# A change to a kernel

A Trainium2 kernel in raw Bass. Each change is traced through the code before it is run; then its result is given, and at the end why.

## The inputs

The reference program's inputs, by name, type and shape:

~~~text
x: float32 [8, 512, 256]
cond_1024: float32 [8, 256]
L0_cond_router_W: float32 [512, 8]
L0_cond_router_bias: float32 [8]
L0_cond_w1: float32 [256, 512]
L0_cond_w3: float32 [256, 512]
L0_cond_w2: float32 [512, 256]
L0_cond_W1e: float32 [8, 256, 256]
L0_cond_W2e: float32 [8, 256, 256]
L1_cond_Wxz: float32 [256, 256]
L1_cond_bxz: float32 [256]
L1_cond_Whz: float32 [256, 256]
L1_cond_bhz: float32 [256]
L1_cond_Wxr: float32 [256, 256]
L1_cond_bxr: float32 [256]
L1_cond_Whr: float32 [256, 256]
L1_cond_bhr: float32 [256]
L1_cond_Wxh: float32 [256, 256]
L1_cond_bxh: float32 [256]
L1_cond_Whh: float32 [256, 256]
L1_cond_bhh: float32 [256]
L1_cond_Whq: float32 [256, 256]
L1_cond_bhq: float32 [256]
~~~

## The kernel

This version passes the check below. Parts that the changes do not touch are left out, as marked.

~~~python
import concourse.bass as bass
from concourse import mybir
from contextlib import ExitStack
def moe_then_gru(nc, x, cond, router_w, router_b, w1, w3, w2, we1, we2,
                 wxz, bxz, whz, bhz, wxr, bxr, whr, bhr, wxh, bxh, whh, bhh, whq, bhq, out):
    F32 = mybir.dt.float32
    ALU = mybir.AluOpType
    ACT = mybir.ActivationFunctionType
    AX = mybir.AxisListType
    B, T, C = x.shape
    P = 128
    TS = P // B
    NT = T // TS
    KC = C // P
    HS = w1.shape[1]
    NE = we1.shape[0]
    HE = we1.shape[2]
    NSH = HS // P
    NUP = NSH + NE
    NDN = 1 + NE
    NG = 4
    GW = C // NG
    Q = 32
    NI = GW // Q
    GATES = 3
    RW = GATES * GW
    TOP_K = 2
    SHARE = 1.0 / (1 + TOP_K)
    HALF = TS // 2
    ctx = ExitStack()
    with ctx:
        def sb(name, shape):
            return ctx.enter_context(nc.sbuf_tensor(name, shape, F32))
        def sem(name):
            return ctx.enter_context(nc.semaphore(name))
        x_all = sb("x_all", [P, NT, C])
        xT_all = sb("xT_all", [P, NT, KC, P])
        cond_tok = sb("cond_tok", [P, C])
        condT = sb("condT", [P, KC, P])
        rw_sb = sb("rw_sb", [P, 2 * KC, NE])
        rbias = sb("rbias", [P, NE])
        w1_sb = sb("w1_sb", [P, KC, HS])
        w3_sb = sb("w3_sb", [P, KC, HS])
        w2_sb = sb("w2_sb", [P, NSH, C])
        we1_sb = sb("we1_sb", [P, NE, KC, HE])
        we2_sb = sb("we2_sb", [P, NE, HE // P, C])
        raw = [sb(f"raw{i}", [P, KC, C]) for i in range(7)]
        ordered = {r: sb(f"ordered{r}", [P, KC, C]) for r in (1, 3, 5, 6)}
# ... lines 49 to 51 left out
        bias_x = sb("bias_x", [P, NG, GATES, GW])
        bias_h = sb("bias_h", [P, NG, GATES, GW])
        bias_q = sb("bias_q", [P, C])
        ident = sb("ident", [P, P])
        zeros = sb("zeros", [P, P])
        rank = sb("rank", [P, NE])
        logits = sb("logits", [P, NT, NE])
        rbase = sb("rbase", [P, NE])
        score = sb("score", [P, NT, NE])
        sel = sb("sel", [P, NT, NE])
        hit = sb("hit", [P, NT, NE])
        first = sb("first", [P, NT, NE])
        mask = sb("mask", [P, NT, NE])
        gates_all = sb("gates_all", [P, NT, NE])
        best = sb("best", [P, NT])
        den = sb("den", [P, NT])
        rden = sb("rden", [P, NT])
        okay = sb("okay", [P, NT])
        xT_cur = sb("xT_cur", [P, KC, P])
        x_cur = sb("x_cur", [P, C])
        gates_cur = sb("gates_cur", [P, NE])
        sig = sb("sig", [P, NSH, P])
        hid = sb("hid", [P, NUP, 2 * P])
# ... lines 75 to 79 left out
        h0_rows = sb("h0_rows", [P, NI, Q])
# ... lines 81 to 89 left out
        h0T = sb("h0T", [P, NI, Q])
        hist = sb("hist", [P, TS, NI, B])
# ... lines 92 to 95 left out
        bank = [ctx.enter_context(nc.psum_tensor(f"bank{i}", [P, 512], F32)) for i in range(8)]
        r_ps, zc_ps = bank[0], bank[1]
        up_ps = bank[2:5]
        dn_ps = bank[5:7]
        misc = bank[7]
        tr_ps = bank[2:6]
        by_token = nc.dram_tensor("gate_inputs_by_token", [P, NG, RW], F32, kind="Internal").ap()
        ld_x = sem("ld_x")
        ld_router = sem("ld_router")
        ld_gru = sem("ld_gru")
        ld_bias = sem("ld_bias")
        ld_w13 = sem("ld_w13")
        ld_w2 = sem("ld_w2")
        ld_we1 = sem("ld_we1")
        ld_we2 = sem("ld_we2")
        ident0 = sem("ident0")
        ident_ready = sem("ident_ready")
        consts_ready = sem("consts_ready")
        ordered_done = sem("ordered_done")
        tr_done = sem("tr_done")
        tr_act = sem("tr_act")
        tr_dve = sem("tr_dve")
        logits_done = sem("logits_done")
        logits_ready = sem("logits_ready")
        score_ready = sem("score_ready")
        gates_ready = sem("gates_ready")
        dve_setup = sem("dve_setup")
        bias_ready = sem("bias_ready")
        xT_loaded = sem("xT_loaded")
        xg_loaded = sem("xg_loaded")
# ... lines 126 to 140 left out
        bits_set = sem("bits_set")
        seeded_r = sem("seeded_r")
        seeded_zc = sem("seeded_zc")
        hT_ready = sem("hT_ready")
# ... lines 145 to 154 left out
        cand_done = sem("cand_done")
        yst_ready = sem("yst_ready")
        y_done = sem("y_done")
        x_res_loaded = sem("x_res_loaded")
        y_bias_done = sem("y_bias_done")
        y_ready = sem("y_ready")
        out_stored = sem("out_stored")
        XG = NT * KC // 4
        WORDER = [(0, "x", 0), (2, "x", 1), (4, "x", 2), (1, "h", 0), (3, "h", 1), (5, "h", 2), (6, "q", 0)]
        WSCALE = {"x": [1.0, 1.0, 1.0], "h": [0.5, 0.5, 0.25], "q": [0.5]}
        WGROUPS = [(r, kind, gate, k) for r, kind, gate in WORDER for k in range(KC)]
        NTR = XG + 1 + len(WGROUPS)
        gru_w = [wxr, whr, wxz, whz, wxh, whh, whq]
        gate_bx = [bxr, bxz, bxh]
        gate_bh = [bhr, bhz, bhh]
        LDX, LDR, LDG = 16 * B, 16 * (2 + B), 16 * (7 + NG)
        LDB = 16 * (2 * GATES * 1 + 1)
        def evacuate(m):
            src = tr_ps[m % 4]
            if m < XG:
                n = 4 // KC
                return xT_all[:, m * n:(m + 1) * n, :, :].rearrange("p n k t -> p (n k t)"), src[:, 0:512], 1.0
            if m == XG:
                return condT[:, :, :].rearrange("p k t -> p (k t)"), src[:, 0:C], 1.0
            _, kind, gate, k = WGROUPS[m - XG - 1]
            s = WSCALE[kind][gate]
            if kind == "x":
                return wxT[:, k, :, gate, :], src[:, 0:C].rearrange("p (j n) -> p j n", j=NG), s
            if kind == "h":
                return whT[:, gate, k, :], src[:, 0:C], s
            return wqT[:, k, :], src[:, 0:C], s
        XP_STEP = 2
        Y_STEP = XP_STEP + KC * GATES
        UNITS = [~0, 0, ~1, 1, ~2, 2, ~3, 3] + list(range(NSH, NE))
        UP_MM = 2 * KC
# ... lines 190 to 207 left out
        def stages(n):
            return 0 <= n < NT, n + 2 < NT, 0 <= n + 1 < NT, 0 <= n - 1 < NT
        def iterations(eng, body):
            for n in (-2, -1, 0, 1):
                body(n, *stages(n), n + 3 < NT)
            with eng.Fori(2, NT - 3) as i:
                body(i, True, True, True, True, True)
            for n in range(NT - 3, NT + 1):
                body(n, *stages(n), n + 3 < NT)
        def above(n, least):
            return n >= least if isinstance(n, int) else True
        block = ctx.enter_context(nc.Block())
        @block.sync
        def _(sp):
            for b in range(B):
                sp.dma_start(x_all[b * TS:(b + 1) * TS, :, :],
                             x[b, :, :].rearrange("(n t) c -> t n c", t=TS)).then_inc(ld_x, 16)
            sp.dma_start(rw_sb[:, :, :], router_w.rearrange("(k p) e -> p k e", p=P)).then_inc(ld_router, 16)
            sp.dma_start(rbias[:, :], router_b.rearrange("(a e) -> a e", a=1).to_broadcast([P, NE])).then_inc(ld_router, 16)
            for b in range(B):
                sp.dma_start(cond_tok[b * TS:(b + 1) * TS, :],
                             cond[b:b + 1, :].to_broadcast([TS, C])).then_inc(ld_router, 16)
            for r in range(7):
                sp.dma_start(raw[r][:, :, :], gru_w[r].rearrange("(o p) c -> p o c", p=P)).then_inc(ld_gru, 16)
            sp.wait_ge(consts_ready, 1)
            for j in range(NG):
                sp.dma_start(h0_rows[Q * j:Q * j + B, :, :], cond[:, GW * j:GW * (j + 1)].rearrange("b (i q) -> b i q", i=NI)).then_inc(ld_gru, 16)
            sp.dma_start(w1_sb[:, :, :], w1.rearrange("(k p) h -> p k h", p=P)).then_inc(ld_w13, 16)
            sp.dma_start(w3_sb[:, :, :], w3.rearrange("(k p) h -> p k h", p=P)).then_inc(ld_w13, 16)
            sp.dma_start(we1_sb[:, :, :, :], we1.rearrange("e (k p) h -> p e k h", p=P)).then_inc(ld_we1, 16)
            sp.dma_start(w2_sb[:, :, :], w2.rearrange("(k p) c -> p k c", p=P)).then_inc(ld_w2, 16)
            sp.dma_start(we2_sb[:, :, :, :], we2.rearrange("e (k p) c -> p e k c", p=P)).then_inc(ld_we2, 16)
            for gate in range(GATES):
                for dst, src in ((bias_x, gate_bx[gate]), (bias_h, gate_bh[gate])):
                    sp.dma_start(dst[:, :, gate, :], src.rearrange("(a j n) -> a j n", a=1, j=NG)
                                 .to_broadcast([P, NG, GW])).then_inc(ld_bias, 16)
            sp.dma_start(bias_q[:, :], bhq.rearrange("(a c) -> a c", a=1).to_broadcast([P, C])).then_inc(ld_bias, 16)
            sp.wait_ge(tr_act, 1)
            sp.dma_start(xT_cur[:, :, :], xT_all[:, 0, :, :]).then_inc(xT_loaded, 16)
            def gate_rows(half, done):
                for j in range(NG):
                    src = by_token[:, j, :].rearrange("(b t) c -> b t c", b=B)[:, half * HALF:(half + 1) * HALF, :]
                    sp.dma_start(xs[Q * j:Q * j + B, half * HALF:(half + 1) * HALF, :], src).then_inc(done, 16)
            def body(n, scan, moe, proj, outs, more):
                if moe:
                    if above(n, -1):
                        sp.wait_ge(acc_done, NDN * (n + 2))
                    sp.wait_ge(gates_ready, 1)
                    sp.dma_start(x_cur[:, :], x_all[:, bass.ds(n + 2, 1), :].rearrange("p a c -> p (a c)")).then_inc(xg_loaded, 16)
                    sp.dma_start(gates_cur[:, :], gates_all[:, bass.ds(n + 2, 1), :].rearrange("p a c -> p (a c)")).then_inc(xg_loaded, 16)
                if proj:
                    sp.wait_ge(acc_done, NDN * (n + 2))
                    sp.dma_start(x_all[:, bass.ds(n + 1, 1), :].rearrange("p a c -> p (a c)"), x1_cur[:, :]).then_inc(x1_stored, 16)
                if outs:
                    if above(n, 2):
                        sp.wait_ge(y_ready, n - 1)
                    if not proj:
                        sp.wait_ge(x1_stored, 16 * n)
                    sp.dma_start(x_res[:, :], x_all[:, bass.ds(n - 1, 1), :].rearrange("p a c -> p (a c)")).then_inc(x_res_loaded, 16)
                if proj:
                    sp.wait_ge(xp_ready, GATES * (n + 2))
                    sp.dma_start(by_token, xproj[:, :, :]).then_inc(xp_stored, 16)
                    sp.wait_ge(xp_stored, 16 * (n + 2))
                    gate_rows(0, xs_first)
                if outs:
                    sp.wait_ge(y_ready, n)
                    sp.dma_start(out_tile(n - 1), y_out[:, :]).then_inc(out_stored, 16)
                if more:
                    sp.wait_ge(up_done, NUP * (n + 3))
                    sp.dma_start(xT_cur[:, :, :], xT_all[:, bass.ds(n + 3, 1), :, :].rearrange("p a k t -> p (a k) t")).then_inc(xT_loaded, 16)
                if proj:
                    if scan:
                        sp.wait_ge(seeded_zc, TS * (n + 1))
                    gate_rows(1, xs_second)
            def out_tile(n):
                return out[:, bass.ds(n * TS, TS), :]
# ... lines 284 to 286 left out
        def _(pool):
            pool.memset(h0_rows[:, :, :], 0.0).then_inc(ident0, 1)
            pool.memset(ident[:, :], 0.0).then_inc(ident0, 1)
            pool.wait_ge(ident0, 2)
            pool.affine_select(out=ident[:, :], in_=ident[:, :], compare_op=ALU.not_equal, fill=1.0, base=0,
                               pattern=[[-1, P]], channel_multiplier=1).then_inc(ident_ready, 1)
            for e in range(NE):
                pool.memset(rank[:, e:e + 1], float(NE - e)).then_inc(ident0, 1)
            pool.memset(zeros[:, :], 0.0).then_inc(ident0, 1)
            pool.memset(xs[:, :, :], 0.0).then_inc(ident0, 1)
            pool.wait_ge(ident0, 2 + NE + 2)
            pool.drain().then_inc(consts_ready, 1)
            pool.wait_ge(ld_gru, LDG)
            for r, w in ordered.items():
                for o in range(KC):
                    pool.tensor_copy(w[:, o, :].rearrange("p (i j c) -> p i j c", i=NI, j=NG),
                                     raw[r][:, o, :].rearrange("p (j i c) -> p i j c", j=NG, i=NI)).then_inc(ordered_done, 1)
        @block.scalar
        def _(act):
            for m in range(0, NTR, 2):
                act.wait_ge(tr_done, m + 1)
                dst, src, s = evacuate(m)
                act.activation(dst, src, ACT.Copy, scale=s).then_inc(tr_act, 1)
            act.wait_ge(logits_ready, 1)
            act.activation(score[:, :, :], logits[:, :, :], ACT.Sigmoid).then_inc(score_ready, 1)
            def consume_up(n, place):
                u, ps = UNITS[place], up_ps[place % len(up_ps)]
                act.wait_ge(up_done, NUP * (n + 2) + place + 1)
                if u < 0:
                    act.activation(sig[:, ~u, :], ps[:, 0:P], ACT.Tanh, scale=0.5).then_inc(sig_done, 1)
                else:
                    act.activation(hid[:, NSH + u, :], ps[:, 0:2 * P], ACT.Gelu).then_inc(gelu_ready, 1)
            def seed(n, s, ps, cols, used, done):
                if isinstance(n, int) and n == 0 and s == 0:
                    act.wait_ge(bits_set, 2)
                    act.wait_ge(consts_ready, 1)
                else:
                    act.wait_ge(used, TS * n + s)
                act.activation(ps[:, 0:cols.stop - cols.start], xs[:, s, cols], ACT.Copy).then_inc(done, 1)
            def seed_r(n, s):
                seed(n, s, r_ps, slice(0, GW), tr_ready, seeded_r)
            def seed_zc(n, s):
                seed(n, s, zc_ps, slice(GW, RW), th_ready, seeded_zc)
            def body(n, scan, moe, proj, outs, more):
                for s in range(TS):
                    after = (n, s + 1) if s + 1 < TS and scan else (n + 1, 0) if s + 1 == TS and proj else None
                    if scan:
                        act.wait_ge(r_done, TS * n + s + 1)
                        act.activation(t_r[:, :, :].rearrange("p i q -> p (i q)"), r_ps[:, 0:GW], ACT.Tanh, scale=0.5).then_inc(tr_ready, 1)
                    if after:
                        seed_r(*after)
                    if scan:
                        act.wait_ge(z_done, TS * n + s + 1)
                        act.activation(t_z[:, :, :].rearrange("p i q -> p (i q)"), zc_ps[:, 0:GW], ACT.Tanh, scale=0.5).then_inc(tz_ready, 1)
                    if outs and s == 0:
                        act.wait_ge(hT_ready, NI * (TS * n + 1))
                        if above(n, 2):
                            act.wait_ge(y_done, n - 1)
                        act.activation(yst[:, :, :].rearrange("p i (b t) -> p i b t", b=B),
                                       hist[:, :, :, :].rearrange("p t i b -> p i b t"), ACT.Copy).then_inc(yst_ready, 1)
                    if moe:
                        for u in ACT_GAP1.get(s, []):
                            consume_up(n, u)
                    if scan:
                        act.wait_ge(c_done, TS * n + s + 1)
                        act.activation(t_h[:, :, :].rearrange("p i q -> p (i q)"), zc_ps[:, GW:2 * GW], ACT.Tanh).then_inc(th_ready, 1)
                    if after:
                        seed_zc(*after)
                    if moe:
                        for u in ACT_GAP2.get(s, []):
                            consume_up(n, u)
                    if scan and s == HALF - 2:
                        act.wait_ge(xs_second, 16 * NG * (n + 1))
                    if proj and s == TS - 2:
                        act.wait_ge(xs_first, 16 * NG * (n + 2))
                    if proj and s == XP_STEP - 1:
                        act.wait_ge(x1T_done, n + 2)
                        act.activation(x1T[:, :, :].rearrange("p k t -> p (k t)"), misc[:, 0:C], ACT.Copy)\
                           .then_inc(x1T_ready, 1)
            iterations(act, body)
        @block.vector
        def _(dve):
            chain = [0]
            def link(ins):
                chain[0] += 1
                ins.then_inc(dve_setup, 1)
                dve.wait_ge(dve_setup, chain[0])
            for m in range(1, NTR, 2):
                dve.wait_ge(tr_done, m + 1)
                dst, src, s = evacuate(m)
                dve.tensor_scalar(dst, src, s, None, ALU.mult).then_inc(tr_dve, 1)
            dve.wait_ge(ld_router, LDR)
            dve.wait_ge(consts_ready, 1)
            dve.wait_ge(logits_done, 1)
            over_tiles = lambda a: a.rearrange("p (a e) -> p a e", a=1).to_broadcast([P, NT, NE])
            over_experts = lambda a: a.rearrange("p (n a) -> p n a", a=1).to_broadcast([P, NT, NE])
            link(dve.tensor_copy(rbase[:, :], misc[:, NT * NE:(NT + 1) * NE]))
            dve.tensor_tensor(logits[:, :, :], misc[:, 0:NT * NE].rearrange("p (n e) -> p n e", e=NE),
                              over_tiles(rbase[:, :]), ALU.add).then_inc(logits_ready, 1)
            dve.wait_ge(score_ready, 1)
            link(dve.tensor_tensor(sel[:, :, :], score[:, :, :], over_tiles(rbias[:, :]), ALU.add))
            for k in range(TOP_K):
                link(dve.tensor_reduce(best[:, :], sel[:, :, :], AX.X, ALU.max))
                link(dve.tensor_tensor(hit[:, :, :], sel[:, :, :], over_experts(best[:, :]), ALU.is_equal))
                link(dve.tensor_tensor(hit[:, :, :], hit[:, :, :], over_tiles(rank[:, :]), ALU.mult))
# ... lines 392 to 395 left out
                    link(dve.scalar_tensor_tensor(sel[:, :, :], first[:, :, :], -1e30, sel[:, :, :], ALU.mult, ALU.add))
                else:
                    link(dve.tensor_tensor(mask[:, :, :], mask[:, :, :], first[:, :, :], ALU.add))
            link(dve.tensor_tensor(score[:, :, :], score[:, :, :], mask[:, :, :], ALU.mult))
            link(dve.tensor_reduce(den[:, :], score[:, :, :], AX.X, ALU.add))
            link(dve.tensor_scalar(okay[:, :], den[:, :], 1e-9, None, ALU.is_gt))
            link(dve.tensor_scalar(rden[:, :], den[:, :], 1e-9, None, ALU.add))
            link(dve.reciprocal(rden[:, :], rden[:, :]))
            link(dve.scalar_tensor_tensor(rden[:, :], rden[:, :], SHARE, okay[:, :], ALU.mult, ALU.mult))
            link(dve.tensor_scalar(okay[:, :], okay[:, :], -SHARE / TOP_K, SHARE / TOP_K, ALU.mult, ALU.add))
            link(dve.tensor_tensor(score[:, :, :], score[:, :, :], over_experts(rden[:, :]), ALU.mult))
            link(dve.tensor_tensor(mask[:, :, :], mask[:, :, :], over_experts(okay[:, :]), ALU.mult))
            dve.tensor_tensor(gates_all[:, :, :], score[:, :, :], mask[:, :, :], ALU.add).then_inc(gates_ready, 1)
            dve.wait_ge(ld_bias, LDB)
            dve.tensor_tensor(bias_x[:, :, :, :], bias_x[:, :, :, :], bias_h[:, :, :, :], ALU.add).then_inc(bias_ready, 1)
            dve.wait_ge(ld_gru, LDG)
            link(dve.transpose(h0T[:, :, :].rearrange("p i q -> p (i q)"), h0_rows[:, :, :].rearrange("p i q -> p (i q)")))
            for i in range(NI):
                dve.tensor_scalar(hist[:, TS - 1, i, :], h0T[:, i, 0:B], 2.0, None, ALU.mult).then_inc(hT_ready, 1)
            def shared_hidden(n, u, second):
                ps = up_ps[UNITS.index(~u) % len(up_ps)]
                if not second:
                    dve.wait_ge(sig_done, NSH * (n + 2) + u + 1)
                    dve.scalar_tensor_tensor(hid[:, u, P:2 * P], sig[:, u, :], 1.0, ps[:, 0:P], ALU.add, ALU.mult)\
                       .then_inc(silu_done, 1)
                else:
                    dve.wait_ge(silu_done, NSH * (n + 2) + u + 1)
                    dve.tensor_tensor(hid[:, u, 0:P], hid[:, u, P:2 * P], ps[:, P:2 * P], ALU.mult).then_inc(shared_ready, 1)
            def accumulate(n, g):
                ps = dn_ps[g % 2]
                dve.wait_ge(dn_done, NDN * (n + 2) + g + 1)
                if g == 0:
                    dve.wait_ge(xg_loaded, 32 * (n + 3))
                    if above(n, -1):
                        dve.wait_ge(acc_done, NDN * (n + 2))
                    dve.scalar_tensor_tensor(acc[:, :], ps[:, 0:C], 0.5 * SHARE, x_cur[:, :], ALU.mult, ALU.add)\
                       .then_inc(acc_done, 1)
                    return
                dve.wait_ge(acc_done, NDN * (n + 2) + g)
                if g == NDN - 1 and above(n, -1):
                    dve.wait_ge(x1T_done, n + 2)
                    dve.wait_ge(x1_stored, 16 * (n + 2))
                dve.scalar_tensor_tensor((x1_cur if g == NDN - 1 else acc)[:, :], ps[:, 0:C], gates_cur[:, g - 1:g],
                                         acc[:, :], ALU.mult, ALU.add).then_inc(acc_done, 1)
# ... lines 440 to 453 left out
            def finish_out(n):
                dve.wait_ge(y_done, n)
                if above(n, 2):
                    dve.wait_ge(y_ready, n - 1)
                dve.tensor_tensor(y_bias[:, :], misc[:, 0:C], bias_q[:, :], ALU.add).then_inc(y_bias_done, 1)
            def add_x1(n):
                dve.wait_ge(y_bias_done, n)
                dve.wait_ge(x_res_loaded, 16 * n)
                if above(n, 2):
                    dve.wait_ge(out_stored, 16 * (n - 1))
                dve.tensor_tensor(y_out[:, :], y_bias[:, :], x_res[:, :], ALU.add).then_inc(y_ready, 1)
            def body(n, scan, moe, proj, outs, more):
                for s in range(TS):
                    old, new = hist[:, (s - 1) % TS, :, :], hist[:, s, :, :]
                    g = NI * (TS * n + s)
                    if scan:
                        dve.wait_ge(tr_ready, TS * n + s + 1)
                        for i in range(NI):
                            dve.transpose(t_rT[:, i, :], t_r[:, i, :]).then_inc(trT_done, 1)
                        for i in range(NI):
                            dve.wait_ge(trT_done, g + i + 1)
                            dve.scalar_tensor_tensor(rhT[:, i, :], t_rT[:, i, 0:B], 1.0, old[:, i, :], ALU.add, ALU.mult)\
                               .then_inc(rhT_ready, 1)
                        dve.wait_ge(tz_ready, TS * n + s + 1)
                        dve.transpose(t_zT[:, :, :].rearrange("p i q -> p (i q)"), t_z[:, :, :].rearrange("p i q -> p (i q)"))\
                           .then_inc(tzT_done, 1)
                        dve.wait_ge(tzT_done, TS * n + s + 1)
                        dve.scalar_tensor_tensor(zsT[:, :, :], t_zT[:, :, 0:B], 1.0, old, ALU.add, ALU.mult)
                    if outs and s == Y_STEP + NI:
                        add_x1(n)
                    if moe:
                        for u, second in SILU_GAP1.get(s, []):
                            shared_hidden(n, u, second)
                    if moe and s in ADD_GAP1:
                        accumulate(n, ADD_GAP1[s])
                    if scan:
                        dve.wait_ge(th_ready, TS * n + s + 1)
                        for i in range(NI):
                            dve.transpose(t_hT[:, i, :], t_h[:, i, :]).then_inc(thT_done, 1)
                        for i in range(NI):
                            dve.wait_ge(thT_done, g + i + 1)
                            dve.scalar_tensor_tensor(candT[:, i, :], t_zT[:, i, 0:B], -1.0, t_hT[:, i, 0:B], ALU.add, ALU.mult)\
                               .then_inc(cand_done, 1)
                        for i in range(NI):
                            dve.wait_ge(cand_done, g + i + 1)
                            dve.scalar_tensor_tensor(new[:, i, :], zsT[:, i, :], 0.5, candT[:, i, :], ALU.mult, ALU.subtract)\
                               .then_inc(hT_ready, 1)
                    if s == 0 and proj:
                        accumulate(n - 1, NDN - 1)
                    if proj and s >= XP_STEP and (s - XP_STEP) % 2 == 1 and s < Y_STEP:
                        add_bias(n, (s - XP_STEP) // 2)
                    if moe:
                        for u, second in SILU_GAP2.get(s, []):
                            shared_hidden(n, u, second)
                    if outs and s == Y_STEP + NI - 1:
                        finish_out(n)
                    if moe and s in ADD_GAP2:
                        accumulate(n, ADD_GAP2[s])
            iterations(dve, body)
        @block.tensor
        def _(pe):
            pe.wait_ge(ident_ready, 1)
            pe.wait_ge(consts_ready, 1)
            for p in (r_ps, zc_ps):
                pe.matmul(p[:, 0:2 * GW], zeros[:, :], zeros[:, 0:2 * GW], start=True, stop=True).then_inc(bits_set, 1)
            def transposes(m):
                if m >= 4:
                    pe.wait_ge(tr_act if m % 2 == 0 else tr_dve, (m - 4) // 2 + 1)
                dst = tr_ps[m % 4]
                if m < XG:
                    blocks = [x_all[:, (4 * m + i) // KC, ((4 * m + i) % KC) * P:((4 * m + i) % KC + 1) * P] for i in range(4)]
                elif m == XG:
                    blocks = [cond_tok[:, k * P:(k + 1) * P] for k in range(KC)]
                else:
                    r, kind, gate, k = WGROUPS[m - XG - 1]
                    blocks = [(raw[r] if kind == "x" else ordered[r])[:, o, k * P:(k + 1) * P] for o in range(KC)]
                for i, blk in enumerate(blocks):
                    last = pe.transpose(dst[:, i * P:(i + 1) * P], blk, ident[:, :])
                last.then_inc(tr_done, 1)
            pe.wait_ge(ld_x, LDX)
            for m in range(XG):
                transposes(m)
            pe.wait_ge(ld_router, LDR)
            transposes(XG)
            pe.wait_ge(ld_gru, LDG)
            pe.wait_ge(ordered_done, len(ordered) * KC)
            for m in range(XG + 1, NTR):
                transposes(m)
            pe.wait_ge(tr_act, XG // 2 + 1)
            pe.wait_ge(tr_dve, XG // 2)
            for k in range(KC):
                pe.matmul(misc[:, NT * NE:(NT + 1) * NE], condT[:, k, :], rw_sb[:, KC + k, :], start=(k == 0), stop=(k == KC - 1))
            for n in range(NT):
                for k in range(KC):
                    last = pe.matmul(misc[:, n * NE:(n + 1) * NE], xT_all[:, n, k, :], rw_sb[:, k, :],
                                     start=(k == 0), stop=(k == KC - 1))
            last.then_inc(logits_done, 1)
            pe.wait_ge(tr_act, (NTR + 1) // 2)
            pe.wait_ge(tr_dve, NTR // 2)
            def up(n, m):
                place, half, k = m // UP_MM, m % UP_MM // KC, m % KC
                u, ring = UNITS[place], len(up_ps)
                if m % UP_MM == 0:
                    if place == 0:
                        pe.wait_ge(xT_loaded, 16 * (n + 3))
                    if place >= ring:
                        before = UNITS[place - ring]
                        if before < 0:
                            pe.wait_ge(shared_ready, NSH * (n + 2) + ~before + 1)
                        else:
                            pe.wait_ge(gelu_ready, NE * (n + 2) + before + 1)
                    elif above(n, -1):
                        pe.wait_ge(gelu_ready, NE * (n + 1) + UNITS[place - ring] + 1)
                if u < 0:
                    w = (w1_sb, w3_sb)[half][:, k, ~u * P:(~u + 1) * P]
                else:
                    w = we1_sb[:, u, k, half * P:(half + 1) * P]
                last = pe.matmul(up_ps[place % ring][:, half * P:(half + 1) * P], w, xT_cur[:, k, :],
                                 start=(k == 0), stop=(k == KC - 1))
                if m % UP_MM == UP_MM - 1:
                    last.then_inc(up_done, 1)
            def down_shared(n, u):
                if u == 0:
                    if above(n, -1):
                        pe.wait_ge(acc_done, NDN * (n + 2))
                pe.wait_ge(shared_ready, NSH * (n + 2) + u + 1)
                last = pe.matmul(dn_ps[0][:, 0:C], hid[:, u, 0:P], w2_sb[:, u, :], start=(u == 0), stop=(u == NSH - 1))
                if u == NSH - 1:
                    last.then_inc(dn_done, 1)
            def down(n, e, k):
                if k == 0:
                    pe.wait_ge(gelu_ready, NE * (n + 2) + e + 1)
                    if e > 0:
                        pe.wait_ge(acc_done, NDN * (n + 2) + e)
                last = pe.matmul(dn_ps[(1 + e) % 2][:, 0:C], hid[:, NSH + e, k * P:(k + 1) * P], we2_sb[:, e, k, :],
                                 start=(k == 0), stop=(k == HE // P - 1))
                if k == HE // P - 1:
                    last.then_inc(dn_done, 1)
            def transpose_x1(n):
                pe.wait_ge(acc_done, NDN * (n + 2))
                if above(n, 2):
                    pe.wait_ge(y_bias_done, n - 1)
                elif above(n, 0):
                    pe.wait_ge(xp_ready, GATES * (n + 1))
                else:
                    pe.wait_ge(logits_ready, 1)
                for k in range(KC):
                    last = pe.transpose(misc[:, k * P:(k + 1) * P], x1_cur[:, k * P:(k + 1) * P], ident[:, :])
                last.then_inc(x1T_done, 1)
            def project(n, q, k):
                if k == 0:
                    if q == 0:
                        pe.wait_ge(x1T_ready, n + 2)
                    if q > 0 or above(n, 0):
                        pe.wait_ge(xp_ready, GATES * (n + 1) + q)
                last = pe.matmul(misc[:, 0:C], x1T[:, k, :],
                                 wxT[:, k, :, :, :].rearrange("p j g c -> p (j g c)")[:, q * C:(q + 1) * C],
                                 start=(k == 0), stop=(k == KC - 1))
                if k == KC - 1:
                    last.then_inc(xp_done, 1)
            def output(n, i, proj):
                if i == 0:
                    pe.wait_ge(yst_ready, n)
                    if proj:
                        pe.wait_ge(xp_ready, GATES * (n + 2))
                    else:
                        pe.wait_ge(y_bias_done, n - 1)
                last = pe.matmul(misc[:, 0:C], yst[:, i, :], wqT[:, i, :], start=(i == 0), stop=(i == NI - 1))
                if i == NI - 1:
                    last.then_inc(y_done, 1)
            def gate_product(ps, col, gate, lhsT, i):
                for j in range(NG):
                    last = pe.matmul(ps[Q * j:Q * j + B, col:col + GW], lhsT[:, i, :],
                                     whT[:, gate, i, j * GW:(j + 1) * GW], start=False, stop=(i == NI - 1),
                                     tile_position=(0, Q * j), skip_group_check=True)
                return last
            def body(n, scan, moe, proj, outs, more):
                for s in range(TS):
                    hT = hist[:, (s - 1) % TS, :, :]
                    g = NI * (TS * n + s)
                    if scan:
                        for i in range(NI):
                            pe.wait_ge(hT_ready, g + i + 1)
                            if i == 0:
                                pe.wait_ge(seeded_r, TS * n + s + 1)
                            last = gate_product(r_ps, 0, 0, hT, i)
                        last.then_inc(r_done, 1)
                        pe.wait_ge(seeded_zc, TS * n + s + 1)
                        for i in range(NI):
                            last = gate_product(zc_ps, 0, 1, hT, i)
                        last.then_inc(z_done, 1)
                    if proj and s == XP_STEP - 1:
                        transpose_x1(n)
                    if proj and XP_STEP <= s < Y_STEP:
                        project(n, (s - XP_STEP) // 2, (s - XP_STEP) % 2)
                    if outs and Y_STEP <= s < Y_STEP + NI:
                        output(n, s - Y_STEP, proj)
                    if moe:
                        for m in UP_GAP1.get(s, []):
                            up(n, m)
                        for e, k in DN_GAP1.get(s, []):
                            down_shared(n, k) if e == "shared" else down(n, e, k)
                    if scan:
                        for i in range(NI):
                            pe.wait_ge(rhT_ready, g + i + 1)
                            if i == 0:
                                pe.wait_ge(tz_ready, TS * n + s + 1)
                            last = gate_product(zc_ps, GW, 2, rhT, i)
                        last.then_inc(c_done, 1)
                    if moe:
                        for m in UP_GAP2.get(s, []):
                            up(n, m)
                        for e, k in DN_GAP2.get(s, []):
                            down_shared(n, k) if e == "shared" else down(n, e, k)
            pe.wait_ge(ld_w13, 32)
            pe.wait_ge(ld_we1, 16)
            pe.wait_ge(ld_w2, 16)
            pe.wait_ge(ld_we2, 16)
            iterations(pe, body)
_INS = ['x', 'cond_1024', 'L0_cond_router_W', 'L0_cond_router_bias', 'L0_cond_w1', 'L0_cond_w3', 'L0_cond_w2',
        'L0_cond_W1e', 'L0_cond_W2e', 'L1_cond_Wxz', 'L1_cond_bxz', 'L1_cond_Whz', 'L1_cond_bhz', 'L1_cond_Wxr',
        'L1_cond_bxr', 'L1_cond_Whr', 'L1_cond_bhr', 'L1_cond_Wxh', 'L1_cond_bxh', 'L1_cond_Whh', 'L1_cond_bhh',
        'L1_cond_Whq', 'L1_cond_bhq']
def kernel(**inputs):
# ... lines 678 to 682 left out
    for name in _INS:
        a = np.ascontiguousarray(inputs[name])
        arrays[f"in_{name}"] = a
        args.append(nc.dram_tensor(f"in_{name}", a.shape, mybir.dt.from_np(a.dtype), kind="ExternalInput").ap())
    args.append(nc.dram_tensor("out_0", arrays["in_x"].shape, mybir.dt.float32, kind="ExternalOutput").ap())
# ... lines 688 to 691 left out
~~~

## The check

Each version is built for the chip and then run in the instruction-level simulator with its race detector on. The run must end, and the outputs must be finite and agree with the reference within bounds. A version can fail by a data race, a semaphore race, a deadlock, NaN or inf, wrong values, a read of memory that it has not written, or a refusal by the build. The simulator fills memory that was never written with NaN and refuses most reads of bytes that still belong to an earlier tile. The race detector takes semaphore waits and drains, with what follows from them, as order. Queue order serves between TensorE's matmuls and transposes, except in the row-tile case below; on another engine it does not order a compute instruction's write after an earlier compute instruction's read, whatever the distance. It also counts as data races, when nothing orders them, two engines on one PSUM bank and 32-partition quadrant, reads included; two matmuls from different row tiles of one tiling mode into one bank and quadrant; and two Pool instructions in which different Q7 cores both read or both write the same 16 partitions, the cores being counted from each operand's start partition. A wait on an engine's compute instruction covers its earlier compute instructions. Most reads of SBUF or PSUM bytes last written under another tensor's name are refused, padding included.

## Change 1, to the kernel above

~~~diff
--- before.py
+++ after.py
@@ -38,6 +38,7 @@
         cond_tok = sb("cond_tok", [P, C])
         condT = sb("condT", [P, KC, P])
         rw_sb = sb("rw_sb", [P, 2 * KC, NE])
+        rw_wide = sb("rw_wide", [P, KC, Q])
         rbias = sb("rbias", [P, NE])
         w1_sb = sb("w1_sb", [P, KC, HS])
         w3_sb = sb("w3_sb", [P, KC, HS])
@@ -98,7 +99,8 @@
         up_ps = bank[2:5]
         dn_ps = bank[5:7]
         misc = bank[7]
-        tr_ps = bank[2:6]
+        tr_ps = bank[0:4]
+        lg_ps = bank[4:6]
         by_token = nc.dram_tensor("gate_inputs_by_token", [P, NG, RW], F32, kind="Internal").ap()
         ld_x = sem("ld_x")
         ld_router = sem("ld_router")
@@ -115,6 +117,10 @@
         tr_done = sem("tr_done")
         tr_act = sem("tr_act")
         tr_dve = sem("tr_dve")
+        rw_zeroed = sem("rw_zeroed")
+        rw_ready = sem("rw_ready")
+        lg_done = sem("lg_done")
+        lgT_ready = sem("lgT_ready")
         logits_done = sem("logits_done")
         logits_ready = sem("logits_ready")
         score_ready = sem("score_ready")
@@ -155,15 +161,18 @@
         cand_done = sem("cand_done")
         yst_ready = sem("yst_ready")
         y_done = sem("y_done")
+        kept_busy = sem("kept_busy")
         x_res_loaded = sem("x_res_loaded")
         y_bias_done = sem("y_bias_done")
         y_ready = sem("y_ready")
         out_stored = sem("out_stored")
         XG = NT * KC // 4
+        TG = NT // (2 * NG)
         WORDER = [(0, "x", 0), (2, "x", 1), (4, "x", 2), (1, "h", 0), (3, "h", 1), (5, "h", 2), (6, "q", 0)]
         WSCALE = {"x": [1.0, 1.0, 1.0], "h": [0.5, 0.5, 0.25], "q": [0.5]}
         WGROUPS = [(r, kind, gate, k) for r, kind, gate in WORDER for k in range(KC)]
         NTR = XG + 1 + len(WGROUPS)
+        LG_AFTER = XG + GATES * KC
         gru_w = [wxr, whr, wxz, whz, wxh, whh, whq]
         gate_bx = [bxr, bxz, bxh]
         gate_bh = [bhr, bhz, bhh]
@@ -219,9 +228,10 @@
         block = ctx.enter_context(nc.Block())
         @block.sync
         def _(sp):
-            for b in range(B):
-                sp.dma_start(x_all[b * TS:(b + 1) * TS, :, :],
-                             x[b, :, :].rearrange("(n t) c -> t n c", t=TS)).then_inc(ld_x, 16)
+            for h in range(2):
+                for b in range(B):
+                    sp.dma_start(x_all[b * TS:(b + 1) * TS, h * NT // 2:(h + 1) * NT // 2, :],
+                                 x[b, h * T // 2:(h + 1) * T // 2, :].rearrange("(n t) c -> t n c", t=TS)).then_inc(ld_x, 16)
             sp.dma_start(rw_sb[:, :, :], router_w.rearrange("(k p) e -> p k e", p=P)).then_inc(ld_router, 16)
             sp.dma_start(rbias[:, :], router_b.rearrange("(a e) -> a e", a=1).to_broadcast([P, NE])).then_inc(ld_router, 16)
             for b in range(B):
@@ -235,13 +245,13 @@
             sp.dma_start(w1_sb[:, :, :], w1.rearrange("(k p) h -> p k h", p=P)).then_inc(ld_w13, 16)
             sp.dma_start(w3_sb[:, :, :], w3.rearrange("(k p) h -> p k h", p=P)).then_inc(ld_w13, 16)
             sp.dma_start(we1_sb[:, :, :, :], we1.rearrange("e (k p) h -> p e k h", p=P)).then_inc(ld_we1, 16)
-            sp.dma_start(w2_sb[:, :, :], w2.rearrange("(k p) c -> p k c", p=P)).then_inc(ld_w2, 16)
-            sp.dma_start(we2_sb[:, :, :, :], we2.rearrange("e (k p) c -> p e k c", p=P)).then_inc(ld_we2, 16)
             for gate in range(GATES):
                 for dst, src in ((bias_x, gate_bx[gate]), (bias_h, gate_bh[gate])):
                     sp.dma_start(dst[:, :, gate, :], src.rearrange("(a j n) -> a j n", a=1, j=NG)
                                  .to_broadcast([P, NG, GW])).then_inc(ld_bias, 16)
             sp.dma_start(bias_q[:, :], bhq.rearrange("(a c) -> a c", a=1).to_broadcast([P, C])).then_inc(ld_bias, 16)
+            sp.dma_start(w2_sb[:, :, :], w2.rearrange("(k p) c -> p k c", p=P)).then_inc(ld_w2, 16)
+            sp.dma_start(we2_sb[:, :, :, :], we2.rearrange("e (k p) c -> p e k c", p=P)).then_inc(ld_we2, 16)
             sp.wait_ge(tr_act, 1)
             sp.dma_start(xT_cur[:, :, :], xT_all[:, 0, :, :]).then_inc(xT_loaded, 16)
             def gate_rows(half, done):
@@ -252,8 +262,8 @@
                 if moe:
                     if above(n, -1):
                         sp.wait_ge(acc_done, NDN * (n + 2))
+                    sp.dma_start(x_cur[:, :], x_all[:, bass.ds(n + 2, 1), :].rearrange("p a c -> p (a c)")).then_inc(xg_loaded, 16)
                     sp.wait_ge(gates_ready, 1)
-                    sp.dma_start(x_cur[:, :], x_all[:, bass.ds(n + 2, 1), :].rearrange("p a c -> p (a c)")).then_inc(xg_loaded, 16)
                     sp.dma_start(gates_cur[:, :], gates_all[:, bass.ds(n + 2, 1), :].rearrange("p a c -> p (a c)")).then_inc(xg_loaded, 16)
                 if proj:
                     sp.wait_ge(acc_done, NDN * (n + 2))
@@ -303,10 +313,15 @@
                                      raw[r][:, o, :].rearrange("p (j i c) -> p i j c", j=NG, i=NI)).then_inc(ordered_done, 1)
         @block.scalar
         def _(act):
+            def copy_logits(eng, h):
+                eng.wait_ge(lg_done, h + 1)
+                eng.activation(hid[:, 2 * h:2 * h + 2, :].rearrange("p u t -> p (u t)"), lg_ps[h][:, :], ACT.Copy).then_inc(lgT_ready, 1)
             for m in range(0, NTR, 2):
                 act.wait_ge(tr_done, m + 1)
                 dst, src, s = evacuate(m)
                 act.activation(dst, src, ACT.Copy, scale=s).then_inc(tr_act, 1)
+                if m == XG:
+                    copy_logits(act, 0)
             act.wait_ge(logits_ready, 1)
             act.activation(score[:, :, :], logits[:, :, :], ACT.Sigmoid).then_inc(score_ready, 1)
             def consume_up(n, place):
@@ -371,21 +386,34 @@
                 chain[0] += 1
                 ins.then_inc(dve_setup, 1)
                 dve.wait_ge(dve_setup, chain[0])
+            dve.memset(rw_wide[:, :, :], 0.0).then_inc(rw_zeroed, 1)
+            over_tiles = lambda a: a.rearrange("p (a e) -> p a e", a=1).to_broadcast([P, NT, NE])
+            over_experts = lambda a: a.rearrange("p (n a) -> p n a", a=1).to_broadcast([P, NT, NE])
             for m in range(1, NTR, 2):
                 dve.wait_ge(tr_done, m + 1)
                 dst, src, s = evacuate(m)
                 dve.tensor_scalar(dst, src, s, None, ALU.mult).then_inc(tr_dve, 1)
-            dve.wait_ge(ld_router, LDR)
-            dve.wait_ge(consts_ready, 1)
-            dve.wait_ge(logits_done, 1)
-            over_tiles = lambda a: a.rearrange("p (a e) -> p a e", a=1).to_broadcast([P, NT, NE])
-            over_experts = lambda a: a.rearrange("p (n a) -> p n a", a=1).to_broadcast([P, NT, NE])
-            link(dve.tensor_copy(rbase[:, :], misc[:, NT * NE:(NT + 1) * NE]))
-            dve.tensor_tensor(logits[:, :, :], misc[:, 0:NT * NE].rearrange("p (n e) -> p n e", e=NE),
-                              over_tiles(rbase[:, :]), ALU.add).then_inc(logits_ready, 1)
-            dve.wait_ge(score_ready, 1)
-            link(dve.tensor_tensor(sel[:, :, :], score[:, :, :], over_tiles(rbias[:, :]), ALU.add))
-            for k in range(TOP_K):
+                if m == XG - 1:
+                    dve.wait_ge(ld_router, LDR)
+                    dve.wait_ge(rw_zeroed, 1)
+                    for k in range(KC):
+                        dve.tensor_copy(rw_wide[:, k, 0:NE], rw_sb[:, k, :]).then_inc(rw_ready, 1)
+                    dve.wait_ge(lg_done, 2)
+                    dve.tensor_copy(hid[:, 2:4, :].rearrange("p u t -> p (u t)"), lg_ps[1][:, :]).then_inc(lgT_ready, 1)
+                if m == LG_AFTER - 1:
+                    dve.wait_ge(logits_done, 1)
+                    link(dve.tensor_copy(rbase[:, :], misc[:, NT * NE:(NT + 1) * NE]))
+                    dve.tensor_tensor(logits[:, :, :], misc[:, 0:NT * NE].rearrange("p (n e) -> p n e", e=NE),
+                                      over_tiles(rbase[:, :]), ALU.add).then_inc(logits_ready, 1)
+            dve.wait_ge(ld_gru, LDG)
+            link(dve.transpose(h0T[:, :, :].rearrange("p i q -> p (i q)"), h0_rows[:, :, :].rearrange("p i q -> p (i q)")))
+            for i in range(NI):
+                dve.tensor_scalar(hist[:, TS - 1, i, :], h0T[:, i, 0:B], 2.0, None, ALU.mult).then_inc(hT_ready, 1)
+            def choose(k):
+                if k == 0:
+                    dve.wait_ge(consts_ready, 1)
+                    dve.wait_ge(score_ready, 1)
+                    link(dve.tensor_tensor(sel[:, :, :], score[:, :, :], over_tiles(rbias[:, :]), ALU.add))
                 link(dve.tensor_reduce(best[:, :], sel[:, :, :], AX.X, ALU.max))
                 link(dve.tensor_tensor(hit[:, :, :], sel[:, :, :], over_experts(best[:, :]), ALU.is_equal))
                 link(dve.tensor_tensor(hit[:, :, :], hit[:, :, :], over_tiles(rank[:, :]), ALU.mult))
@@ -396,22 +424,21 @@
                     link(dve.scalar_tensor_tensor(sel[:, :, :], first[:, :, :], -1e30, sel[:, :, :], ALU.mult, ALU.add))
                 else:
                     link(dve.tensor_tensor(mask[:, :, :], mask[:, :, :], first[:, :, :], ALU.add))
-            link(dve.tensor_tensor(score[:, :, :], score[:, :, :], mask[:, :, :], ALU.mult))
-            link(dve.tensor_reduce(den[:, :], score[:, :, :], AX.X, ALU.add))
-            link(dve.tensor_scalar(okay[:, :], den[:, :], 1e-9, None, ALU.is_gt))
-            link(dve.tensor_scalar(rden[:, :], den[:, :], 1e-9, None, ALU.add))
-            link(dve.reciprocal(rden[:, :], rden[:, :]))
-            link(dve.scalar_tensor_tensor(rden[:, :], rden[:, :], SHARE, okay[:, :], ALU.mult, ALU.mult))
-            link(dve.tensor_scalar(okay[:, :], okay[:, :], -SHARE / TOP_K, SHARE / TOP_K, ALU.mult, ALU.add))
-            link(dve.tensor_tensor(score[:, :, :], score[:, :, :], over_experts(rden[:, :]), ALU.mult))
-            link(dve.tensor_tensor(mask[:, :, :], mask[:, :, :], over_experts(okay[:, :]), ALU.mult))
-            dve.tensor_tensor(gates_all[:, :, :], score[:, :, :], mask[:, :, :], ALU.add).then_inc(gates_ready, 1)
-            dve.wait_ge(ld_bias, LDB)
-            dve.tensor_tensor(bias_x[:, :, :, :], bias_x[:, :, :, :], bias_h[:, :, :, :], ALU.add).then_inc(bias_ready, 1)
-            dve.wait_ge(ld_gru, LDG)
-            link(dve.transpose(h0T[:, :, :].rearrange("p i q -> p (i q)"), h0_rows[:, :, :].rearrange("p i q -> p (i q)")))
-            for i in range(NI):
-                dve.tensor_scalar(hist[:, TS - 1, i, :], h0T[:, i, 0:B], 2.0, None, ALU.mult).then_inc(hT_ready, 1)
+            def make_gates():
+                link(dve.tensor_tensor(score[:, :, :], score[:, :, :], mask[:, :, :], ALU.mult))
+                link(dve.tensor_reduce(den[:, :], score[:, :, :], AX.X, ALU.add))
+                link(dve.tensor_scalar(okay[:, :], den[:, :], 1e-9, None, ALU.is_gt))
+                link(dve.tensor_scalar(rden[:, :], den[:, :], 1e-9, None, ALU.add))
+                link(dve.reciprocal(rden[:, :], rden[:, :]))
+                link(dve.scalar_tensor_tensor(rden[:, :], rden[:, :], SHARE, okay[:, :], ALU.mult, ALU.mult))
+                link(dve.tensor_scalar(okay[:, :], okay[:, :], -SHARE / TOP_K, SHARE / TOP_K, ALU.mult, ALU.add))
+                link(dve.tensor_tensor(score[:, :, :], score[:, :, :], over_experts(rden[:, :]), ALU.mult))
+                link(dve.tensor_tensor(mask[:, :, :], mask[:, :, :], over_experts(okay[:, :]), ALU.mult))
+                dve.tensor_tensor(gates_all[:, :, :], score[:, :, :], mask[:, :, :], ALU.add).then_inc(gates_ready, 1)
+            def gate_biases():
+                dve.wait_ge(ld_bias, LDB)
+                dve.tensor_tensor(bias_x[:, :, :, :], bias_x[:, :, :, :], bias_h[:, :, :, :], ALU.add).then_inc(bias_ready, 1)
+            SETUP = {1: lambda: choose(0), 3: lambda: choose(1), 6: make_gates, 15: gate_biases}
             def shared_hidden(n, u, second):
                 ps = up_ps[UNITS.index(~u) % len(up_ps)]
                 if not second:
@@ -509,13 +536,13 @@
                         finish_out(n)
                     if moe and s in ADD_GAP2:
                         accumulate(n, ADD_GAP2[s])
+                    if isinstance(n, int) and n == -2 and s in SETUP:
+                        SETUP[s]()
             iterations(dve, body)
         @block.tensor
         def _(pe):
             pe.wait_ge(ident_ready, 1)
             pe.wait_ge(consts_ready, 1)
-            for p in (r_ps, zc_ps):
-                pe.matmul(p[:, 0:2 * GW], zeros[:, :], zeros[:, 0:2 * GW], start=True, stop=True).then_inc(bits_set, 1)
             def transposes(m):
                 if m >= 4:
                     pe.wait_ge(tr_act if m % 2 == 0 else tr_dve, (m - 4) // 2 + 1)
@@ -530,32 +557,51 @@
                 for i, blk in enumerate(blocks):
                     last = pe.transpose(dst[:, i * P:(i + 1) * P], blk, ident[:, :])
                 last.then_inc(tr_done, 1)
-            pe.wait_ge(ld_x, LDX)
-            for m in range(XG):
-                transposes(m)
+            for h in range(2):
+                pe.wait_ge(ld_x, LDX * (h + 1))
+                for m in range(h * XG // 2, (h + 1) * XG // 2):
+                    transposes(m)
             pe.wait_ge(ld_router, LDR)
             transposes(XG)
-            pe.wait_ge(ld_gru, LDG)
-            pe.wait_ge(ordered_done, len(ordered) * KC)
-            for m in range(XG + 1, NTR):
-                transposes(m)
+            pe.wait_ge(rw_ready, KC)
             pe.wait_ge(tr_act, XG // 2 + 1)
             pe.wait_ge(tr_dve, XG // 2)
+            for h in range(2):
+                for k in range(KC):
+                    for j in range(NG):
+                        first_tile = (h * NG + j) * TG
+                        last = pe.matmul(lg_ps[h][Q * j:Q * (j + 1), :], rw_wide[:, k, :],
+                                         xT_all[:, first_tile:first_tile + TG, k, :],
+                                         start=(k == 0), stop=(k == KC - 1), tile_position=(0, Q * j), skip_group_check=True)
+                last.then_inc(lg_done, 1)
+            pe.wait_ge(ld_gru, LDG)
+            for m in range(XG + 1, LG_AFTER + 1):
+                transposes(m)
             for k in range(KC):
                 pe.matmul(misc[:, NT * NE:(NT + 1) * NE], condT[:, k, :], rw_sb[:, KC + k, :], start=(k == 0), stop=(k == KC - 1))
-            for n in range(NT):
-                for k in range(KC):
-                    last = pe.matmul(misc[:, n * NE:(n + 1) * NE], xT_all[:, n, k, :], rw_sb[:, k, :],
-                                     start=(k == 0), stop=(k == KC - 1))
+            for h in range(2):
+                pe.wait_ge(lgT_ready, h + 1)
+                for i in range(TG):
+                    last = pe.matmul(misc[:, 0:NT * NE].rearrange("p (h j i e) -> p h i j e", h=2, j=NG, i=TG)[:, h, i, :, :],
+                                     hid[:, 2 * h:2 * h + 2, :].rearrange("p u t -> p (u t)")[:, i * P:(i + 1) * P],
+                                     ident[:, :].rearrange("p (j q) -> p j q", j=NG)[:, :, 0:NE], start=True, stop=True)
             last.then_inc(logits_done, 1)
+            pe.wait_ge(ordered_done, len(ordered) * KC)
+            for m in range(LG_AFTER + 1, NTR):
+                transposes(m)
             pe.wait_ge(tr_act, (NTR + 1) // 2)
             pe.wait_ge(tr_dve, NTR // 2)
+            for p in (r_ps, zc_ps):
+                pe.matmul(p[:, 0:2 * GW], zeros[:, :], zeros[:, 0:2 * GW], start=True, stop=True).then_inc(bits_set, 1)
             def up(n, m):
                 place, half, k = m // UP_MM, m % UP_MM // KC, m % KC
                 u, ring = UNITS[place], len(up_ps)
                 if m % UP_MM == 0:
                     if place == 0:
                         pe.wait_ge(xT_loaded, 16 * (n + 3))
+                        if isinstance(n, int) and n == -2:
+                            pe.wait_ge(ld_w13, 32)
+                            pe.wait_ge(ld_we1, 16)
                     if place >= ring:
                         before = UNITS[place - ring]
                         if before < 0:
@@ -576,6 +622,9 @@
                 if u == 0:
                     if above(n, -1):
                         pe.wait_ge(acc_done, NDN * (n + 2))
+                    else:
+                        pe.wait_ge(ld_w2, 16)
+                        pe.wait_ge(ld_we2, 16)
                 pe.wait_ge(shared_ready, NSH * (n + 2) + u + 1)
                 last = pe.matmul(dn_ps[0][:, 0:C], hid[:, u, 0:P], w2_sb[:, u, :], start=(u == 0), stop=(u == NSH - 1))
                 if u == NSH - 1:
@@ -627,6 +676,9 @@
                                      whT[:, gate, i, j * GW:(j + 1) * GW], start=False, stop=(i == NI - 1),
                                      tile_position=(0, Q * j), skip_group_check=True)
                 return last
+            def keep_busy(count):
+                for _ in range(count):
+                    pe.matmul(up_ps[0][:, 0:2 * P], zeros[:, :], w1_sb[:, 0, 0:2 * P], start=True, stop=True).then_inc(kept_busy, 1)
             def body(n, scan, moe, proj, outs, more):
                 for s in range(TS):
                     hT = hist[:, (s - 1) % TS, :, :]
@@ -653,6 +705,8 @@
                             up(n, m)
                         for e, k in DN_GAP1.get(s, []):
                             down_shared(n, k) if e == "shared" else down(n, e, k)
+                    elif scan:
+                        keep_busy(1)
                     if scan:
                         for i in range(NI):
                             pe.wait_ge(rhT_ready, g + i + 1)
@@ -665,10 +719,8 @@
                             up(n, m)
                         for e, k in DN_GAP2.get(s, []):
                             down_shared(n, k) if e == "shared" else down(n, e, k)
-            pe.wait_ge(ld_w13, 32)
-            pe.wait_ge(ld_we1, 16)
-            pe.wait_ge(ld_w2, 16)
-            pe.wait_ge(ld_we2, 16)
+                    elif scan:
+                        keep_busy(2)
             iterations(pe, body)
 _INS = ['x', 'cond_1024', 'L0_cond_router_W', 'L0_cond_router_bias', 'L0_cond_w1', 'L0_cond_w3', 'L0_cond_w2',
         'L0_cond_W1e', 'L0_cond_W2e', 'L1_cond_Wxz', 'L1_cond_bxz', 'L1_cond_Whz', 'L1_cond_bhz', 'L1_cond_Wxr',
~~~

### Trace

1. The hunks in order.
- New `rw_wide` [P, KC, 32].
- `tr_ps` moves from banks 2-5 to banks 0-3, and `lg_ps` takes banks 4-5.
- New semaphores `rw_zeroed`, `rw_ready`, `lg_done`, `lgT_ready`, `kept_busy`; new constants TG and LG_AFTER.
- SP: the x load is split into two halves on `ld_x`; the w2/we2 loads go later; the `x_cur` DMA goes ahead of `gates_ready`.
- ACT: `copy_logits` after m == XG, into `hid`.
- DVE: `rw_wide` memset and copies, a copy of `lg_ps[1]`, logits at m == LG_AFTER-1; routing setup goes into `SETUP` steps at n = -2.
- PE: `bits_set` matmuls after the transposes; two `ld_x` waits; column-tiled logits, then an identity transpose into `misc`; weight waits move into `up` and `down_shared`; `keep_busy` in bank 2.

2. Shapes. `lg_ps[h][:, :]` is 512 wide and its rhs is TG*128 wide, so TG = 4, NT = 32, XG = 16. `project` uses steps of 2, so KC = 2, C = 256, GW = 64, NI = 2. The logits view is "(h j i e)" with 2*4*4 = 32 tiles. LG_AFTER = 16 + 6 = 22. With Gate rows at Q*j for B rows, LDX = 16*B, that is, one half's worth of x DMAs.

3. Banks 0-3 for transposes: does `bits_set` clash with evacuation? The two zero matmuls now follow `pe.wait_ge(tr_act, (NTR + 1) // 2)` and `pe.wait_ge(tr_dve, NTR // 2)`, so every reader of banks 0 and 1 has finished. Seeds wait `bits_set` 2. `start=True` clears the bits and the columns 0:128 are written. Closed.

4. Wide logits. `rw_wide` is zeroed, DVE waits `rw_zeroed` 1 and `ld_router`, then copies columns 0:NE, with `rw_ready` reaching 2; PE waits KC = 2. xT_all is complete through `tr_act` 9 (m = 0..16) and `tr_dve` 8 (m = 1..15). For each j the output is quadrant j, and k=0 starts only that quadrant, so k=1 accumulates correctly: the Trainium skill's PSUM page says that the zero region is bank × quadrants written. All four use row tile 0, so there is no row-tile conflict. The rhs is [128, 4, 128] against a 512-column output: equal element counts; the Trainium skill does not say more.

5. `lgT_ready` is incremented by ACT (h=0) and DVE (h=1), and PE waits 1 then 2. Can DVE's increment satisfy the wait for ACT's copy? Before it PE runs transposes 17..22. m = 22 waits `tr_act` ≥ 18//2+1 = 10, which is ACT's evacuation of m=18, after `copy_logits` in ACT's queue. m = 21 waits `tr_dve` ≥ 9, which is DVE's m=17, after its copy at m=15. A wait on an engine's compute instruction covers its earlier compute instructions, so both increments precede the first wait. The reads of `hid` are safe.

6. Identity product. lhsT is `hid` rows 32j+e by 128 tokens, rhs picks columns 32j+e, out[token, j, e] lands at tile (h*4+j)*4+i. That matches `first_tile` + i. `start=True` repeats clear only bits, so the conditional term at NT*NE keeps its data. DVE reads `misc` after `logits_done`; `transpose_x1(-1)` waits `logits_ready`. DVE later overwrites `hid` 0:4 after `logits_done`. Closed.

7. Deadlock in the preamble? DVE at m=15 waits `lg_done` 2, for which PE needs tr_dve 8 (already incremented by m=15), tr_act 9 (ACT increments before `copy_logits`) and `rw_ready`. At m=21 DVE waits `logits_done`; PE gets there needing only DVE's m=17. ACT's sigmoid waits `logits_ready`, given at m=21. No cycle.

8. `SETUP`. At n=-2, `choose(0)` at s=1, `choose(1)` at 3, gates at 6, biases at 15. All chained by `link`; `rbias` was covered by the `ld_router` wait at m=15, rank by `consts_ready`. Could `accumulate(-2, 0)` come before s=6 and starve on `xg_loaded`? The ADD_GAP tables and part of `choose` are left out, as is `add_bias`; not decided here.

9. `keep_busy` runs where scan holds without moe, n = 30 and 31. It writes bank 2. Last readers of bank 2 are ACT or DVE at n=29; PE's `down` and `down_shared` of n=29 wait `gelu_ready` and `shared_ready` for every unit. `zeros` and `w1_sb` were waited for. `kept_busy` has no waiter. Closed.

10. Weight waits. `up` at place 0 of n=-2 waits `ld_w13` 32 and `ld_we1` 16; `down_shared` at u=0 waits `ld_w2` and `ld_we2`. Each is the semaphore's full total. The expert downs follow the shared one in `dn_done` order, since `accumulate` takes g=0 as shared.

11. Split x load. SP issues `for h in range(2): for b in range(B)`, which is 2B DMAs back to back, all `.then_inc(ld_x, 16)`, with no wait between them. Total is 2*LDX. PE does `pe.wait_ge(ld_x, LDX * (h + 1))`: for h=0 that is half the total, with all 2B DMAs possibly in flight. Must the first B be the ones that filled it? The Trainium skill's DMA page states that completion is not FIFO per issuing engine, that each of up to 16 engines adds its own +1, and that two DMAs in flight sharing one semaphore let a wait pass on the later one's early increments. So part of a second-half DMA's increments can satisfy the first wait while a first-half DMA still writes.

12. Does any other line order them? SP has no `ld_x` wait. PE's only prior waits are `ident_ready` and `consts_ready`, both from Pool work unrelated to x. Nothing orders the second-half increments after PE's first wait. The old code waited once, for the whole total. So the wait at value LDX can be met by different sets of increments, and transposes 0..7 then read x_all tiles 0..15 behind it. The second wait, at 2*LDX, is the full total and sound.

13. The moved `x_cur` DMA at n=-2 reads x_all tile 0 after only `tr_act` 1, which rests on that same first wait; it inherits the hazard. Previously `gates_ready` implied the full load. Its count is fine: `xg_loaded` 32 is the sum of both DMAs, and the next pair waits for `acc_done`.

14. Weighing. Logits layout, banks, semaphores of the new copies and the tail matmuls hold. The certain fault is `ld_x` waited at half its total with all the loads in flight. It is the first wait on loaded data that PE meets, and it is faulty by structure on every schedule; the unordered reads of x_all come just after it. The forecast is a semaphore race on `ld_x`, with a data race on `x_all` as its consequence.

Verdict before the run: it fails with a semaphore race (chance of passing: 9 in 100).

### Result

The version failed with a semaphore race.

~~~text
SemaphoreRace: PE (I-4400) waits for semaphore $100 ld_x >= 128, which can be met by SP (I-52) (incremented it to 16), SP (I-53) (incremented it to 32), SP (I-54) (incremented it to 48), SP (I-55) (incremented it to 64), SP (I-56) (incremented it to 80), SP (I-57) (incremented it to 96), SP (I-58) (incremented it to 112), SP (I-59) (incremented it to 128) and also by SP (I-60) (incremented it to 144), SP (I-61) (incremented it to 160), SP (I-62) (incremented it to 176), SP (I-63) (incremented it to 192), SP (I-64) (incremented it to 208), SP (I-65) (incremented it to 224), SP (I-66) (incremented it to 240), SP (I-67) (incremented it to 256): on hardware the wait may pass after either.
~~~

## Trying a fix

Steps 11 and 12 of the trace found this fault: PE's wait for `ld_x` >= 128 is `LDX * 1` with B = 8, and SP's I-60 to I-67, the second half, can fill it as well as I-52 to I-59. Each half needs its own semaphore, which keeps the early transposes.

~~~diff
--- before.py
+++ after.py
@@ -104,4 +104,5 @@
         by_token = nc.dram_tensor("gate_inputs_by_token", [P, NG, RW], F32, kind="Internal").ap()
         ld_x = sem("ld_x")
+        ld_x_late = sem("ld_x_late")
         ld_router = sem("ld_router")
         ld_gru = sem("ld_gru")
@@ -232,5 +233,5 @@
                 for b in range(B):
                     sp.dma_start(x_all[b * TS:(b + 1) * TS, h * NT // 2:(h + 1) * NT // 2, :],
-                                 x[b, h * T // 2:(h + 1) * T // 2, :].rearrange("(n t) c -> t n c", t=TS)).then_inc(ld_x, 16)
+                                 x[b, h * T // 2:(h + 1) * T // 2, :].rearrange("(n t) c -> t n c", t=TS)).then_inc((ld_x, ld_x_late)[h], 16)
             sp.dma_start(rw_sb[:, :, :], router_w.rearrange("(k p) e -> p k e", p=P)).then_inc(ld_router, 16)
             sp.dma_start(rbias[:, :], router_b.rearrange("(a e) -> a e", a=1).to_broadcast([P, NE])).then_inc(ld_router, 16)
@@ -559,5 +560,5 @@
                 last.then_inc(tr_done, 1)
             for h in range(2):
-                pe.wait_ge(ld_x, LDX * (h + 1))
+                pe.wait_ge((ld_x, ld_x_late)[h], LDX)
                 for m in range(h * XG // 2, (h + 1) * XG // 2):
                     transposes(m)
~~~

Each semaphore now totals 128, and PE waits for that whole total, so no other increment can meet either wait. The `x_cur` load of tile 0 follows `tr_act` 1 and so the sound first wait. `lgT_ready` is ordered by the waits of transposes 21 and 22. One more semaphore is used. What stays open is a deadlock if the left-out ADD_GAP tables place `accumulate(-2, 0)` before `make_gates`, and the left-out lines of `choose`. Chance of passing: 82 in 100.

The patched version passed the check.

The run confirms that each half's wait now needs its own eight DMAs, and shows no second fault; the patched version was not run on a chip. The patch cures the fault at the cost of one semaphore and keeps the early start: the second half's loads may still be in flight during the first transposes. The forecast's two open points, the ADD_GAP tables and the left-out lines of `choose`, did not fail in this check. No other printed place needs mending.

## Why change 1 failed

A wait is sound if every increment that it does not count is ordered after the wait, or after the increments that it counts. The later loads' increments were ordered after neither. SP issued all sixteen loads with no wait between them, and completion is not FIFO per issuing engine.

Before the change these lines were protected because the awaited count was the whole total.

On a chip. The Trainium skill's DMA page reports stale reads on trn2 from two in-flight DMAs that share a semaphore, so the fault can give wrong data on a chip; no run of this kernel on a chip is shown.

The trace in hindsight. The forecast was right. Steps 11 and 12 decided it, and they hold. One detail is too broad: step 8 says of the `SETUP` steps "All chained by `link`", but `gate_biases` uses no `link`, only `ld_bias` and `bias_ready`, and the last write of `make_gates` increments `gates_ready` instead. Nothing in the verdict rests on it. Step 8 left the `SETUP` timing open because the ADD_GAP tables are not printed, and step 10's order of the expert downs leans on unprinted DN_GAP tables. The patched version keeps those lines, so its pass settles both for this check. The data race on `x_all` and the early `x_cur` read of step 13 are likely consequences that the message does not report; the same repair removes their cause.

To carry over. When a load is split so that a consumer can start on the first part, check whether every later increment of the same semaphore is ordered after the partial wait, or after the increments that this wait counts. If not, give each part its own semaphore and wait for its full total, or have the issuing engine wait for the first part's count before it issues the rest.
